# A change to a kernel

A Trainium2 kernel in raw Bass. Each change is traced through the code before it is run; then its result is given, and at the end why.

## The inputs

From the reference program:

~~~python
kernel_name = 'mk_adaln_d1_jaxref_r4_33bfbf'
_drawn_inputs = setup_inputs
def setup_inputs(seed: int=0):
    np.random.seed(seed)
    _w = jnp.asarray
    def _L0_attn_setup():
        import jax, jax.numpy as jnp
        import numpy as np
        EPS = 1.1920929e-07
        def _rms(x):
            return x * jax.lax.rsqrt(jnp.mean(x * x, axis=-1, keepdims=True) + EPS)
        key = jax.random.key(seed)
        k0, k1, k2, k3 = jax.random.split(key, 4)
        B, S, D, DFF = (4, 512, 512, 2048)
        x = jax.random.normal(k0, (B, S, D), dtype=jnp.float32)
        w_qkv = jax.random.normal(k1, (3 * D, D), dtype=jnp.float32) * 0.02
        w_swiglu = jax.random.normal(k2, (2 * DFF, D), dtype=jnp.float32) * 0.02
        w_out = jax.random.normal(k3, (D, DFF), dtype=jnp.float32) * 0.02
        return {'x': x, 'w_qkv': w_qkv, 'w_swiglu': w_swiglu, 'w_out': w_out}
    _L0_attn_in = _L0_attn_setup()
    def _L0_ffn_setup():
        import jax, jax.numpy as jnp
        import numpy as np
        K = 2
        def gelu(v):
            return jax.nn.gelu(v, approximate=False)
        key = jax.random.key(seed)
        ks = jax.random.split(key, 10)
        B, S, D, H, E = (4, 512, 512, 256, 8)
        SH = 2 * H
        u = lambda k_, shape, b: jax.random.uniform(k_, shape, jnp.float32, -b, b)
        return {'x': jax.random.normal(ks[0], (B, S, D), jnp.float32), 'gate_w': u(ks[1], (D, E), 1.0 / D), 'w1': u(ks[2], (E, D, H), 1.0 / D), 'b1': u(ks[3], (E, H), 1.0 / np.sqrt(D)), 'w2': u(ks[4], (E, H, D), 1.0 / H), 'b2': u(ks[5], (E, D), 1.0 / np.sqrt(H)), 'shared_w1': u(ks[6], (D, SH), 1.0 / D), 'shared_b1': u(ks[7], (SH,), 1.0 / np.sqrt(D)), 'shared_w2': u(ks[8], (SH, D), 1.0 / SH), 'shared_b2': u(ks[9], (D,), 1.0 / np.sqrt(SH))}
    _L0_ffn_in = _L0_ffn_setup()
    _L0_c = _w((lambda *s: np.random.randn(*s).astype(np.float32) * 0.05)(2, 512))
    _L0_wmod = _w((lambda *s: np.random.randn(*s).astype(np.float32) * 0.05)(512, 6 * 512) * 512 ** (-0.5))
    _d = {'L0_attn_x': _L0_attn_in['x'], 'L0_attn_w_qkv': _L0_attn_in['w_qkv'], 'L0_attn_w_swiglu': _L0_attn_in['w_swiglu'], 'L0_attn_w_out': _L0_attn_in['w_out'], 'L0_ffn_gate_w': _L0_ffn_in['gate_w'], 'L0_ffn_w1': _L0_ffn_in['w1'], 'L0_ffn_b1': _L0_ffn_in['b1'], 'L0_ffn_w2': _L0_ffn_in['w2'], 'L0_ffn_b2': _L0_ffn_in['b2'], 'L0_ffn_shared_w1': _L0_ffn_in['shared_w1'], 'L0_ffn_shared_b1': _L0_ffn_in['shared_b1'], 'L0_ffn_shared_w2': _L0_ffn_in['shared_w2'], 'L0_ffn_shared_b2': _L0_ffn_in['shared_b2'], 'L0_c': _L0_c, 'L0_wmod': _L0_wmod}
    _x0 = _d['L0_attn_x']
    _d['L0_attn_x'] = jax.random.normal(jax.random.fold_in(jax.random.key(seed), 1), (2, 2048, 512), dtype=_x0.dtype)
    del _x0
    return _d
def setup_inputs(seed=0):
    import zlib
    import numpy as np
    out = dict(_drawn_inputs(seed))
    spreads = {}
    factors = {'L0_attn_w_qkv': 8.0,
     'L0_attn_w_swiglu': 8.0,
     'L0_attn_w_out': 8.0,
     'L0_ffn_gate_w': 170.887,
     'L0_ffn_w1': 200.0,
     'L0_ffn_b1': 200.0,
     'L0_ffn_w2': 187.852,
     'L0_ffn_b2': 200.0,
     'L0_ffn_shared_w1': 200.0,
     'L0_ffn_shared_b1': 200.0,
     'L0_ffn_shared_w2': 200.0,
     'L0_ffn_shared_b2': 200.0}
    for name, (base, spread) in spreads.items():
        noise = np.random.default_rng([zlib.crc32(name.encode()), seed]).standard_normal(out[name].shape)
        drawn = base * np.exp(spread * noise) if base else spread * noise
        out[name] = jnp.asarray(drawn.astype(out[name].dtype))
    for name, factor in factors.items():
        out[name] = (out[name] * factor).astype(out[name].dtype)
    return out
~~~

## The kernel

This version passes the check below. Parts that the changes do not touch are left out, as marked.

~~~python
from collections import namedtuple
from contextlib import ExitStack
import math
import concourse.bass as bass
from concourse import mybir
F32 = mybir.dt.float32
F32R = mybir.dt.float32r
I32 = mybir.dt.int32
U32 = mybir.dt.uint32
ALU = mybir.AluOpType
ACT = mybir.ActivationFunctionType
AX_X = mybir.AxisListType.X
P = 128
TT = 512
LN_EPS = 1e-05
W_EPS = 1e-06
# ... lines 17 to 22 left out
KB = 1024
BASE = 16512
SIZE = 212832
V_SA, V_CA, V_GA, V_SB, V_CB, V_GB = range(6)
MOD_ORDER = (V_CA, V_SA, V_GA, V_SB, V_CB, V_GB)
def build(nc, x_tok, c, wmod, w_qkv, w_swi, w_sh, w_exp, b1s, b1r, b2p, b2s, gate_w, ident, tri, rank, tokid, ebase,
          thr, jota, steps, dues, jcol_in, list0, zrows, out):
    N, D = x_tok.shape
    NT = N // TT
    NC = D // P
    NB_SEQ = c.shape[1] // NC
    T_SEQ = NT // NB_SEQ
    E = gate_w.shape[1] // NC
    NSUB = TT // P
    NG = N // P
    G_SEQ = NG // NB_SEQ
# ... lines 39 to 46 left out
    MOE_W = w_sh.shape[2]
    NSLOT = (2 * N + E * (P - 1)) // P
# ... lines 49 to 56 left out
    E_PLACE = (32, 48, 64, 80, 0, 16, 96, 112)
# ... lines 58 to 65 left out
    mod_dram = nc.dram_tensor("mod_rows", (6, NB_SEQ, D), F32, kind="Internal").ap()
    ctx = ExitStack()
    with ctx:
        def at(name, kb, shape, dt=F32):
            return nc.alloc_sbuf_tensor_at(name, shape, dt, offset=BASE + int(kb * KB))
        def sem(name):
            return ctx.enter_context(nc.semaphore(name))
        def sems(suffix, names):
            return namedtuple("Sems", names)(*[sem(f"{n}_{suffix}") for n in names.split()])
# ... lines 75 to 77 left out
        e_t, W_t, kv_sum, den_t = [[at(f"{n}{i}", 4 * k + 2 * i, [P, D]) for i in range(2)]
# ... lines 79 to 81 left out
        w_t, kv_t = [[at(f"{n}{i}", 24 + 4 * k + 2 * i, [P, D]) for i in range(2)] for k, n in enumerate(("w_t", "kv_t"))]
# ... lines 83 to 99 left out
        xr = at("xr", 164, [P, 2 * NSUB, D])
        xc_hi = at("xc_hi", 180, [P, 2, D], F32R)
        xc_lo = at("xc_lo", 184, [P, 2, D], F32R)
        gain_a = [at(f"gain_a{q}", 188 + 4 * q, [P, D]) for q in range(NB_SEQ)]
        shift_a = [at(f"shift_a{q}", 190 + 4 * q, [P, D]) for q in range(NB_SEQ)]
        junk = [at(f"junk{i}", 200 + 2 * i, [P, D]) for i in range(2)]
# ... lines 106 to 112 left out
        ga_t = [at(f"ga_t{q}", 192 + 2 * q, [P, D]) for q in range(NB_SEQ)]
# ... lines 114 to 153 left out
        tri_t = sm("tri_t", [P, P])
        ident_t = sm("ident_t", [P, P])
        tab_at = small[0]
        tab = nc.alloc_sbuf_tensor_at("tab", [P, 2, NSLOT], I32, offset=BASE + tab_at)
        c_t = sm("c_t", [P, NC * NB_SEQ])
        c_e = sm("c_e", [P, NC * NB_SEQ])
# ... lines 160 to 165 stand in the diff
        r2_a = sm("r2_a", [P, 2, NSUB])
        ms_a = sm("ms_a", [P, 2, 2])
        sd_a = sm("sd_a", [P, 2, 2])
        rk_a = sm("rk_a", [P, 2, 2])
        u_a = sm("u_a", [P, 2])
        a_a = sm("a_a", [P, 2])
# ... lines 172 to 201 left out
        bank = [ctx.enter_context(nc.psum_tensor(f"bank{i}", [P, TT], F32)) for i in range(8)]
        b_qk, b_x = bank[6], bank[7]
# ... lines 204 to 210 left out
        set_ok = sem("set_ok")
        c_exp, c_silu = sem("c_exp"), sem("c_silu")
        mod_mm, mod_row, gain_ok, shift_ok = [sem(n) for n in ("mod_mm", "mod_row", "gain_ok", "shift_ok")]
        mod_st = sem("mod_st")
        x0_in, xa_in, x_in, r_in = sem("x0_in"), sem("xa_in"), sem("x_in"), sem("r_in")
        r_st, x1_st, out_st = sem("r_st"), sem("x1_st"), sem("out_st")
# ... lines 217 to 223 stand in the diff
        n2 = sems("norm_2", "h_ok x1_ok tr_ok hT_ok logit_mm rows_ok lt_mm d_ok th_ok mask_ok rk_mm pos_ok gt_ok gt_tr gr_ok "
                         "cnt_mm tab_ok")
        lst_st = sem("lst_st")
        b_in, tb_in, gs_in = sem("b_in"), sem("tb_in"), sem("gs_in")
        b2_ok, g_st = sem("b2_ok"), sem("g_st")
# ... lines 229 to 236 left out
        rt = sems("routed", "tr_ok xh_ok xl_ok up u1_ok u_ok gl_ok gt_ok gh_ok gl_lo dn og_ok gr_ok o_ok")
        PASS = {"b": 0, "c": 1, "s": 2}
# ... lines 239 to 244 left out
        def piece_of(i):
# ... lines 246 to 254 left out
            at_ = E_PLACE[e] * KB // 4 + part * 2 * MOE_W
            both = w_all[:, at_:at_ + 2 * MOE_W].rearrange("p (m k n) -> p m k n", k=2, n=n)
            return w_exp[e, part], both[:, :, 0, :], both[:, :, 1, :], MOE_W
        def part_of(h):
            k, two = h // 2, slice(h % 2 * 2, h % 2 * 2 + 2)
            cols = slice(k * D, (k + 1) * D)
            return raw_q[:, two, cols], w_blk[:, 1 + two.start:1 + two.stop, 0, cols], w_blk[:, 1 + two.start:1 + two.stop, 1, cols]
        SP_PIECES = 8
        def norm_bank(u):
            return b_x if u < LAST else bank[6]
        block = ctx.enter_context(nc.Block())
        @block.sync
        def _(sp):
# ... lines 268 to 276 left out
            def load_wmod(k):
                sp.dma_start(wmod_t[k % 3][:, :], wmod[MOD_ORDER[k]]).then_inc(wmod_in[k % 3], 16)
            def store_mod(k):
                sp.wait_ge(mod_row, k - 1)
                sp.dma_start(mod_dram[MOD_ORDER[k]], wmod_t[k % 3][0:NB_SEQ, 0:D]).then_inc(mod_st, 16)
            def store_y(g):
                sp.wait_ge(a.y_ok, g + 1)
# ... lines 284 to 289 left out
            load_wmod(0)
            load_wmod(1)
            sp.dma_start(xr[:, 0:1, :], rows_of(0)).then_inc(x0_in, 16)
            for dst, src in ((ident_t, ident), (tri_t, tri)):
                sp.dma_start(dst[:, :], src).then_inc(turn_in, 16)
            load_part(0)
            sp.dma_start(xr[:, 1:NSUB, :], rows_of(1, NSUB - 1)).then_inc(xa_in, 16)
            load_part(1)
            load_part(2)
# ... lines 299 to 318 stand in the diff
                    store_mod(g)
                if g == 3:
                    sp.wait_ge(mod_st, 16 * (2 * NB_SEQ + 2))
                    load_wmod(5)
                if g in (5, 6, 8, 10):
# ... lines 324 to 329 left out
                if g == NG - 4:
                    sp.wait_ge(mod_st, 16 * (2 * NB_SEQ + 4))
# ... lines 332 to 335 left out
            def load_bcast(dst, v, q):
                sp.dma_start(dst[:, :], mod_dram[v, q:q + 1, :].broadcast_to([P, D])).then_inc(bc_in, 16)
# ... lines 338 to 344 left out
            store_y(NG - 2)
            sp.wait_ge(a.tr_ok, NG)
            load_r(x_tok, 0)
            sp.wait_ge(a.rk_ok, NG)
            load_bcast(ga_t[0], V_GA, 0)
            load_bcast(ga_t[1], V_GA, 1)
            load_bcast(a1_t, V_CA, 0)
            load_bcast(b1_t, V_SA, 0)
            store_y(NG - 1)
            next_x("b", 1)
            for t in range(NT):
                nxt = ("b", t + 2) if t + 2 < NT else ("c", t + 2 - NT)
                next_x(*nxt)
                if t == T_SEQ - 1:
                    sp.wait_ge(r0_ok, NSUB * T_SEQ)
                    load_bcast(a1_t, V_CA, 1)
                    load_bcast(b1_t, V_SA, 1)
# ... lines 362 to 368 left out
            def second_norm_out(u):
                for g in range(NSUB):
                    sp.wait_ge(n2.h_ok, NSUB * u + g + 1)
# ... lines 372 to 380 left out
            def load_gain(q):
                sp.dma_start(gbs_t[q][:, :], mod_dram[V_GB, q:q + 1, :].broadcast_to([P, D])).then_inc(gs_in, 16)
# ... lines 383 to 452 left out
        def _(pool):
# ... lines 454 to 476 left out
            pool.wait_ge(a.mm, 3 * NG)
# ... lines 478 to 480 left out
            pool.wait_ge(y_st, 16 * NG)
# ... lines 482 to 520 left out
            def gather(j):
                if j >= NR:
                    pool.wait_ge(rt.tr_ok, j - NR + 1)
# ... lines 524 to 526 left out
            def scatter(j):
# ... lines 528 to 532 left out
                pool.indirect_dma_start(
                    out, bass.IndirectOffsetOnAxis(ap=ids_t[:, j:j + 1], axis=0), o_t[j % NO][:, :], None,
                    compute_op=ALU.add).then_inc(sc_st[j % NA], 16)
# ... lines 536 to 566 left out
        def _(pe):
# ... lines 568 to 581 left out
            def modulate(dst, k, lhs):
# ... lines 583 to 586 left out
                ins.then_inc(mod_mm, 1)
            bank_w, bank_e, bank_kv, bank_h = bank[0:4]
            def turn_group(g):
                pe.wait_ge(a.h_ok, g + 1)
                if g > 0:
                    pe.wait_ge(a.lo_ok, g)
                if 3 <= g < 7:
                    pe.wait_ge(mod_row, g - 2)
                for m in range(NC):
                    ins = nc.tensor.transpose(bank_h[:, m * P:(m + 1) * P], xr[:, g % (2 * NSUB), m * P:(m + 1) * P],
                                              ident_t[:, :])
                ins.then_inc(a.tr_ok, 1)
            def project(g, k):
                i = 3 * g + k
                if k == 0:
                    pe.wait_ge(a.lo_ok, g + 1)
                if i >= 4:
                    g4, k4 = (i - 4) // 3, (i - 4) % 3
                    if k4 == 2:
                        pe.wait_ge(a.kv_ok, g4 + 1)
                    else:
                        pe.wait_ge(a.we_ok, 2 * g4 + k4 + 1)
                for m in range(NC):
                    if g == 0 and m % 2 == 0:
                        pe.wait_ge(part_ok, 2 * k + m // 2 + 1)
                    tok = slice(m * P, (m + 1) * P)
                    ins = by_tokens(bank[4 + i % 4][:, :], xc_hi[:, g % 2, tok], xc_lo[:, g % 2, tok],
                                    w_blk[:, 1 + m, :, :], k * D, m == 0, m == NC - 1)
                ins.then_inc(a.mm, 1)
            def sums(g):
                pe.wait_ge(a.we_ok, 2 * g + 2)
                if g > 0:
                    pe.wait_ge(a.den_ok, g)
                for m in range(NC):
                    at_ = slice(m * P, (m + 1) * P)
                    ins = nc.tensor.transpose(bank_w[:, at_], w_t[g % 2][:, at_], ident_t[:, :])
                ins.then_inc(a.cum, 1)
                for m in range(NC):
                    at_ = slice(m * P, (m + 1) * P)
                    ins = nc.tensor.transpose(bank_e[:, at_], e_t[g % 2][:, at_], ident_t[:, :])
                ins.then_inc(a.cum, 1)
                pe.wait_ge(a.kv_ok, g + 1)
                if g > 0:
# ... lines 630 to 636 stand in the diff
            pe.wait_ge(c_silu, 2)
            modulate(bank[0][:, :], 0, same_rows(0))
            modulate(bank[1][:, :], 1, same_rows(0))
            pe.wait_ge(turn_in, 32)
            turn_group(0)
            for g in range(NG):
                project(g, 0)
                if g == 1:
                    pe.wait_ge(gain_ok, 1)
                    modulate(bank[0][:, :], 1, same_rows(1))
                if 0 < g and g + 1 < NG:
                    turn_group(g + 1)
                project(g, 1)
                if g == 0:
                    modulate(bank[2][:, :], 0, same_rows(1))
# ... lines 652 to 654 left out
                if g == 1:
                    pe.wait_ge(gain_ok, NB_SEQ)
                    pe.wait_ge(shift_ok, NB_SEQ)
# ... lines 658 to 660 left out
                if 1 <= g < 5:
                    pe.wait_ge(a.lo_ok, g + 2)
                    modulate(bank_h[0:NB_SEQ, :], g + 1, lambda m: c_t[:, m * NB_SEQ:(m + 1) * NB_SEQ])
            def up2(p, t, s):
# ... lines 665 to 668 left out
                first = NC * (NT * PASS[p] + t) if s == 0 else None
                for half in range(2):
# ... lines 671 to 674 left out
                    from_x(bank[4 + o % 3][:, :], w, half * QKV_W, first if half == 0 else None).then_inc(f.up, 1)
            def up1(t, s):
# ... lines 677 to 681 left out
                from_x(bank[4 + s % 2][:, :], w_shr[:, s, :, :], 0, NC * (NT * PASS["s"] + t) if s == 0 else None).then_inc(f.up, 1)
            def down(p, t, s, w, col, nb):
# ... lines 684 to 686 left out
                for g in range(NSUB):
                    if s == 0:
                        if t > 0:
                            pe.wait_ge(f.ev_ok, NSUB * (t - 1) + g + 1)
                        elif p != "b":
                            pe.wait_ge(ffn["b" if p == "c" else "c"].ev_ok, NSUB * LAST + g + 1)
                        elif g == 0:
                            pe.wait_ge(a.den_ok, NG)
                            pe.wait_ge(a.sum_ok, NG)
# ... lines 696 to 705 left out
            def rows_to_hT(u, g):
                pe.wait_ge(n2.h_ok, NSUB * u + g + 1)
# ... lines 708 to 711 left out
                ins.then_inc(n2.tr_ok, 1)
# ... lines 713 to 724 left out
            def ranks_of(u):
                pe.wait_ge(n2.mask_ok, u + 1)
                at_ = norm_bank(u)[:, 0:NSUB * E]
                nc.tensor.matmul(at_, tri_t[:, :], mask[:, :, :], start=True, stop=False)
                nc.tensor.matmul(at_, mean_w[:, :], prev[:, :, :], start=False, stop=True).then_inc(n2.rk_mm, 1)
# ... lines 730 to 734 left out
            pe.wait_ge(a.kv_ok, NG - 1)
            pe.wait_ge(a.we_ok, 2 * NG)
# ... lines 737 to 763 left out
            def slot_rows(j):
# ... lines 765 to 770 left out
                ins.then_inc(rt.tr_ok, 1)
# ... lines 772 to 869 left out
        def _(act):
            nc.scalar.preload_act_table_set(EXP_LN_SET)
            act.wait_ge(c_in, 16)
            nc.scalar.activation(c_e[:, :], c_t[:, :], ACT.Exp, scale=-1.0).then_inc(c_exp, 1)
            n_chain = [0]
            def then(ins):
                n_chain[0] += 1
                ins.then_inc(act_chain, 1)
                act.wait_ge(act_chain, n_chain[0])
            def split(ready, count):
                act.wait_ge(ready, count)
                for m in range(NC):
                    nc.scalar.activation(ch(x_hi, m), ch(x_t, m), ACT.Copy).then_inc(xh_ok, 1)
            def weights_hi(h):
                raw_, hi, _ = part_of(h)
                act.wait_ge(part_in[h // 2], 16)
                ins = nc.scalar.activation(hi, raw_, ACT.Copy).then_inc(part_hi, 1)
# ... lines 887 to 889 left out
            def take_shift(q):
                act.wait_ge(mod_mm, 2 * (q + 1))
                nc.scalar.activation(shift_a[q][:, :], bank[1 if q == 0 else 0][:, :], ACT.Copy).then_inc(shift_ok, 1)
            def columns_hi(g):
                act.wait_ge(a.tr_ok, g + 1)
                if g >= 2:
                    act.wait_ge(a.mm, 3 * (g - 1))
                nc.scalar.activation(xc_hi[:, g % 2, :], bank[3][:, :], ACT.Copy).then_inc(a.hi_ok, 1)
            def square_h(g):
                act.wait_ge(a.h_ok, g + 1)
                act.wait_ge(a.sq_ok, g)
                nc.scalar.activation(junk[0][:, :], xr[:, g % (2 * NSUB), :], ACT.Square,
                                     accum_out=ss_a[:, g // NSUB % 2, g % NSUB:g % NSUB + 1]).then_inc(a.sq_ok, 1)
            def seed_spread(t, first=0, end=NSUB):
                act.wait_ge(a.va_ok, t + 1 if (t, first) == (0, 0) else t + 2)
                then(nc.scalar.activation(sv_a[:, 0, first:end], va_a[:, t % 2, first:end], ACT.Ln))
                nc.scalar.activation(sv_a[:, 0, first:end], sv_a[:, 0, first:end], ACT.Exp, scale=-0.5).then_inc(a.sv_ok, 1)
            def seed_root(t):
                act.wait_ge(a.sq_ok, NSUB * (t + 1))
                act.wait_ge(a.r_ok, t)
                then(nc.scalar.activation(sv_a[:, 1, :], ss_a[:, t % 2, :], ACT.Ln, bias=eps_rms, scale=1.0 / D))
                nc.scalar.activation(sv_a[:, 1, :], sv_a[:, 1, :], ACT.Exp, scale=-0.5).then_inc(a.ss_ok, 1)
            def square(g, k):
                i = 3 * g + k
                act.wait_ge(a.mm, i + 1)
                act.wait_ge(a.ms_ok, 2 * g + k)
                nc.scalar.activation(junk[1][:, :], bank[4 + i % 4][:, :], ACT.Square,
                                     accum_out=ms_a[:, g % 2, k:k + 1]).then_inc(a.ms_ok, 1)
            def seed(g):
                act.wait_ge(a.ms_ok, 2 * g + 2)
                act.wait_ge(a.r_ok, g // NSUB + 1)
                then(nc.scalar.activation(sd_a[:, g % 2, :], ms_a[:, g % 2, :], ACT.Ln, bias=eps_rms,
                                          scale=r2_a[:, g // NSUB % 2, g % NSUB:g % NSUB + 1]))
                nc.scalar.activation(sd_a[:, g % 2, :], sd_a[:, g % 2, :], ACT.Exp, scale=-0.5).then_inc(a.seed_ok, 1)
            def exponential(g, k, dst):
                i = 3 * g + k
                act.wait_ge(a.rk_ok, g + 1)
                if g >= 2:
                    act.wait_ge(a.cum, 3 * (g - 2) + k + 1)
# ... lines 929 to 947 stand in the diff
                then(nc.scalar.activation(rec_t[:, :], den_t[g % 2][:, :], ACT.Ln, scale=SEED_SCALE))
                nc.scalar.activation(rec_t[:, :], rec_t[:, :], ACT.Exp, scale=-1.0,
                                     bias=seed_shift).then_inc(a.rec_ok, 1)
            def take_row(k):
                act.wait_ge(mod_mm, k + 3)
                nc.scalar.activation(wmod_t[k % 3][0:NB_SEQ, 0:D], bank[3][0:NB_SEQ, :], ACT.Copy).then_inc(mod_row, 1)
            seed_spread(0, 0, 1)
# ... lines 955 to 960 left out
            seed_spread(0, 1, NSUB)
            weights_hi(4)
            weights_hi(5)
            square_h(0)
            for g in range(NG):
                square(g, 0)
                if g + 1 < NG:
                    columns_hi(g + 1)
                if g == 0:
                    for n in range(1, NSUB):
                        square_h(n)
                    seed_root(0)
# ... lines 973 to 985 stand in the diff
                exponential(g, 1, e_t)
# ... lines 987 to 994 stand in the diff
                    split(x_in, 16)
            def block_bc(p, t, s):
                f = ffn[p]
                act.wait_ge(f.up, 2 * (NB * t + s) + 1)
                nc.scalar.activation(act_t[:, s % 2, :], bank[4 + 2 * s % 3][:, :], ACT.Silu).then_inc(f.act_ok, 1)
                act.wait_ge(f.s_ok, NB * t + s + 1)
                nc.scalar.activation(s_hi[:, s % 3, :], s_t[:, s % 2, :], ACT.Copy).then_inc(f.sh_ok, 1)
            def block_s(t, s):
# ... lines 1003 to 1006 left out
                nc.scalar.activation(s_t[:, s % 2, :], bank[4 + s % 2][:, :], ACT.Gelu,
                                     bias=b1s_t[:, s:s + 1]).then_inc(f.act_ok, 1)
# ... lines 1009 to 1011 left out
                nc.scalar.activation(s_hi[:, (NB_S * t + s) % 3, :], s_t[:, s % 2, :], ACT.Copy).then_inc(f.sh_ok, 1)
            def take_hT(u, g):
                act.wait_ge(n2.tr_ok, NSUB * u + g + 1)
# ... lines 1015 to 1017 left out
                nc.scalar.activation(rows(hT)[:, :, g * P:(g + 1) * P],
                                     norm_bank(u)[:, :].rearrange("p (m n) -> p m n", m=NC), ACT.Copy).then_inc(n2.hT_ok, 1)
            def take_logits(u):
                act.wait_ge(n2.logit_mm, u + 1)
                nc.scalar.activation(lg_rows[:, :], norm_bank(u)[0:E, :], ACT.Copy).then_inc(n2.rows_ok, 1)
            def take_gates(u):
# ... lines 1024 to 1026 left out
                nc.scalar.activation(gr_t[:, :], norm_bank(u)[0:GK, :], ACT.Copy).then_inc(n2.gr_ok, 1)
            def tanh(u):
                act.wait_ge(n2.d_ok, u + 1)
                nc.scalar.activation(th[:, :], m1[:, :], ACT.Tanh, scale=0.5).then_inc(n2.th_ok, 1)
            nc.scalar.preload_act_table_set(SILU_SET)
            for p in "bc":
                for t in range(NT):
                    for s in range(NB):
# ... lines 1035 to 1041 stand in the diff
                            if t >= 2 and s == 1:
                                tanh(t - 2)
                            if t >= 2 and s == 3:
                                take_gates(t - 2)
                            if 4 <= s < 8:
                                take_hT(t - 1, s - 4)
# ... lines 1048 to 1054 left out
            def take_gin(t):
# ... lines 1056 to 1060 left out
                nc.scalar.activation(gin[t % 2][:, :], graw[:, :], ACT.Copy).then_inc(gin_ok, 1)
# ... lines 1062 to 1085 left out
            bank_x, bank_g = bank[4:6], bank[0:2]
            def slot_x(j):
                act.wait_ge(rt.tr_ok, j + 1)
                if j >= 2:
                    act.wait_ge(rt.up, j - 1)
                nc.scalar.activation(xT_hi[:, j % 2, :], bank_x[j % 2][:, :], ACT.Copy).then_inc(rt.xh_ok, 1)
# ... lines 1092 to 1096 left out
            def slot_g(j):
# ... lines 1098 to 1100 left out
                nc.scalar.activation(gT_hi[:, j % 2, :], bank_g[j % 2][:, 0:H], ACT.Copy).then_inc(rt.gh_ok, 1)
            def slot_o(j):
# ... lines 1103 to 1105 left out
                nc.scalar.activation(p_t[j % 2][:, :], bank_o[j % 2][:, :], ACT.Copy,
                                     scale=gate_t[:, j:j + 1]).then_inc(rt.og_ok, 1)
            bank_o = bank[2:4]
# ... lines 1109 to 1123 left out
        def _(dve):
            nc.vector.memset(eps_ln, LN_EPS)
            nc.vector.memset(eps_rms, RMS_EPS)
            nc.vector.memset(seed_shift, math.log(SEED_SCALE))
            nc.vector.memset(mean_w[:, :], 1.0).then_inc(set_ok, 1)
            n_chain = [0]
            def then(ins):
                n_chain[0] += 1
                ins.then_inc(dve_chain, 1)
                dve.wait_ge(dve_chain, n_chain[0])
            dve.wait_ge(c_exp, 1)
            then(nc.vector.tensor_scalar(c_e[:, :], c_e[:, :], 1.0, None, ALU.add))
# ... lines 1136 to 1138 left out
            nc.vector.tensor_copy(c_b[:, :, :], c_t[:, :].rearrange("p (k o) -> p k o", o=1).broadcast_to(
                [P, NC * NB_SEQ, P])).then_inc(c_silu, 1)
# ... lines 1141 to 1152 left out
            def take_gain(q):
                dve.wait_ge(mod_mm, 1 + 2 * q)
                nc.vector.tensor_scalar(gain_a[q][:, :], bank[2 * q][:, :], 1.0, None, ALU.add).then_inc(gain_ok, 1)
            def statistics(g):
                if g == 0:
                    dve.wait_ge(x0_in, 16)
                else:
# ... lines 1160 to 1168 stand in the diff
                step = sqv[:, 0:dst.shape[1]]
                then(nc.vector.tensor_tensor(step, seed_, seed_, ALU.mult))
                then(nc.vector.scalar_tensor_tensor(out=step, in0=step, scalar=-0.5, in1=of, op0=ALU.mult, op1=ALU.mult))
                then(nc.vector.scalar_tensor_tensor(out=dst, in0=step, scalar=1.5, in1=seed_, op0=ALU.add, op1=ALU.mult))
            def spread(t, first=0, end=NSUB):
                dve.wait_ge(a.sv_ok, t + 1 if (t, first) == (0, 0) else t + 2)
                dve.wait_ge(a.va_ok, t + 1 if (t, first) == (0, 0) else t + 2)
                one_step(rs_a[:, t % 2, first:end], sv_a[:, 0, first:end], va_a[:, t % 2, first:end])
            def norm(g):
                t, n = g // NSUB, g % NSUB
                q = t // T_SEQ
                row = xr[:, g % (2 * NSUB), :]
                dve.wait_ge(gain_ok, q + 1)
                then(nc.vector.scalar_tensor_tensor(out=row, in0=row, scalar=mv_a[:, t % 2, n, 0:1], in1=gain_a[q][:, :],
                                                    op0=ALU.subtract, op1=ALU.mult))
                if g > 0:
                    dve.wait_ge(shift_ok, q + 1)
                    shift(g)
            def shift(g):
                t, n = g // NSUB, g % NSUB
                row = xr[:, g % (2 * NSUB), :]
                by = shift_a[t // T_SEQ] if g > 0 else bank[1]
                nc.vector.scalar_tensor_tensor(out=row, in0=row, scalar=rs_a[:, t % 2, n:n + 1], in1=by[:, :],
                                               op0=ALU.mult, op1=ALU.add).then_inc(a.h_ok, 1)
            def roots(t):
                dve.wait_ge(a.sq_ok, NSUB * (t + 1))
                pair = r_pair[:, t % 2, :, :]
                then(nc.vector.tensor_scalar(var_t[:, :], ss_a[:, t % 2, :], 1.0 / D, RMS_EPS, ALU.mult, ALU.add))
                dve.wait_ge(a.ss_ok, t + 1)
                one_step(rstd[:, :], sv_a[:, 1, :], var_t[:, :])
                nc.vector.tensor_copy(pair[:, :, 0], rstd[:, :])
                then(nc.vector.tensor_scalar(pair[:, :, 1], rstd[:, :], -1.0, None, ALU.mult))
                nc.vector.scalar_tensor_tensor(out=r2_a[:, t % 2, :], in0=rstd[:, :], scalar=1.0 / D, in1=rstd[:, :],
                                               op0=ALU.mult, op1=ALU.mult).then_inc(a.r_ok, 1)
            def columns_lo(g):
                dve.wait_ge(a.hi_ok, g + 1)
                nc.vector.tensor_tensor(xc_lo[:, g % 2, :], bank[3][:, :], xc_hi[:, g % 2, :].bitcast(F32),
                                        ALU.subtract).then_inc(a.lo_ok, 1)
            def scales(g):
                t, n = g // NSUB, g % NSUB
                dve.wait_ge(a.r_ok, t + 1)
                dve.wait_ge(a.ms_ok, 2 * g + 2)
                then(nc.vector.tensor_scalar(u_a[:, :], ms_a[:, g % 2, :], r2_a[:, t % 2, n:n + 1], RMS_EPS, ALU.mult,
                                             ALU.add))
                dve.wait_ge(a.seed_ok, g + 1)
# ... lines 1214 to 1218 left out
                nc.vector.scalar_tensor_tensor(out=rk_a[:, g % 2, :], in0=b_a[:, :], scalar=1.5, in1=y0_a[:, :],
                                               op0=ALU.add, op1=ALU.mult).then_inc(a.rk_ok, 1)
            def k_times_v(g):
                t, n = g // NSUB, g % NSUB
                dve.wait_ge(a.mm, 3 * g + 3)
                dve.wait_ge(a.we_ok, 2 * g + 1)
                if g >= 2:
                    dve.wait_ge(a.cum, 3 * (g - 1))
                nc.vector.scalar_tensor_tensor(out=kv_t[g % 2][:, :], in0=bank[4 + (3 * g + 2) % 4][:, :],
                                               scalar=r_pair[:, t % 2, n, 0:1], in1=w_t[g % 2][:, :], op0=ALU.mult,
                                               op1=ALU.mult).then_inc(a.kv_ok, 1)
            def in_chunks(t):
                return t[:, :].rearrange("p (c n) -> p c n", c=NC)
            def denominator(g):
                dve.wait_ge(a.cum, 3 * g + 1)
                dve.wait_ge(a.den_ok, g)
                for m in range(NC):
                    at_ = slice(m * P, (m + 1) * P)
                    from_ = W_EPS if g % G_SEQ == 0 else W_t[(g - 1) % 2][:, (m + 1) * P - 1:(m + 1) * P]
                    ins = nc.vector.tensor_tensor_scan(W_t[g % 2][:, at_], bank[0][:, at_], tri_t[:, :], from_, ALU.add,
                                                       ALU.bypass)
                then(ins)
# ... lines 1241 to 1246 stand in the diff
                if g >= 3:
                    dve.wait_ge(y_st, 16 * (g - 2))
                y = y_t[g % 3][:, :]
                n_chain[0] += 1
                nc.vector.tensor_tensor(den_t[g % 2][:, :], den_t[g % 2][:, :], rec_t[:, :], ALU.mult).then_inc(dve_chain, 1)
                then(nc.vector.tensor_tensor(y, kv_sum[g % 2][:, :], rec_t[:, :], ALU.mult))
                nc.vector.scalar_tensor_tensor(out=y, in0=den_t[g % 2][:, :], scalar=2.0, in1=y, op0=ALU.subtract,
                                               op1=ALU.mult, reverse0=True).then_inc(a.y_ok, 1)
            then(statistics(0))
            deviations(0, 0, 1)
            spread(0, 0, 1)
            take_gain(0)
            norm(0)
            weights_lo(0)
            dve.wait_ge(mod_mm, 2)
# ... lines 1262 to 1266 left out
            for g in range(1, NSUB):
                ins = statistics(g)
# ... lines 1269 to 1272 left out
            spread(0, 1, NSUB)
            norm(1)
            columns_lo(1)
            norm(2)
            norm(3)
            roots(0)
            scales(0)
            for m in range(NSUB):
                ins = statistics(NSUB + m)
            then(ins)
            deviations(1)
            take_gain(1)
            for g in range(1, NG):
                t, n = g // NSUB + 1, g % NSUB
                k_times_v(g - 1)
                if g >= 2:
# ... lines 1289 to 1315 stand in the diff
                f = ffn[p]
                dve.wait_ge(f.up, 2 * (NB * t + s) + 2)
                dve.wait_ge(f.act_ok, NB * t + s + 1)
                nc.vector.tensor_tensor(s_t[:, s % 2, :], act_t[:, s % 2, :], bank[4 + (2 * s + 1) % 3][:, :],
                                        ALU.mult).then_inc(f.s_ok, 1)
# ... lines 1321 to 1323 left out
            def token_stats():
# ... lines 1325 to 1327 left out
                for g in range(NSUB):
                    ins = nc.vector.bn_aggr(mv[:, g, :], stat[:, g, :])
                then(ins)
                then(nc.vector.tensor_scalar(var_t[:, :], mv[:, :, 1], LN_EPS, None, ALU.add))
                then(nc.vector.tensor_scalar(half_t[:, :], var_t[:, :].bitcast(I32), 1, None, ALU.logical_shift_right))
                then(nc.vector.tensor_scalar(rstd[:, :].bitcast(I32), half_t[:, :], -1.0, float(RSQRT_MAGIC),
                                             ALU.mult, ALU.add))
                for _ in range(3):
# ... lines 1336 to 1338 left out
                    then(nc.vector.scalar_tensor_tensor(out=rstd[:, :], in0=sqv[:, :], scalar=1.5, in1=rstd[:, :],
                                                        op0=ALU.add, op1=ALU.mult))
# ... lines 1341 to 1353 left out
            def rows_for_c(q):
                dve.wait_ge(bc_in, 16 * (10 + 4 * q))
                fix_gain(gb_t, tmp[0])
                then(nc.vector.tensor_scalar(cb1[:, :], cb1[:, :], 1.0, None, ALU.add))
                then(nc.vector.tensor_tensor(gbb[:, :], gbb[:, :], gb_t[:, :], ALU.mult))
            def first_residual(t, g):
# ... lines 1360 to 1363 left out
                then(nc.vector.tensor_tensor(r_t[:, g, :], r_t[:, g, :], b1_t[:, :], ALU.add))
                nc.vector.tensor_tensor(r_t[:, g, :], r_t[:, g, :], z[:, :], ALU.add).then_inc(r0_ok, 1)
            def gain_and_add(f, t, gain):
                before = n_chain[0]
                for g in range(NSUB + 1):
# ... lines 1369 to 1374 left out
                    if g >= 1:
                        dve.wait_ge(dve_chain, before + g)
                        nc.vector.tensor_tensor(r_t[:, g - 1, :], r_t[:, g - 1, :], tmp[(g - 1) % 2][:, :],
                                                ALU.add).then_inc(f.ev_ok, 1)
# ... lines 1379 to 1385 left out
            def second_norm(u, g):
                if u > 0:
                    dve.wait_ge(hr_st, 16 * NSUB * u)
                    dve.wait_ge(n2.tr_ok, NSUB * (u - 1) + g + 1)
# ... lines 1390 to 1392 left out
                nc.vector.tensor_tensor(h, h, sbb[:, :], ALU.add).then_inc(n2.h_ok, 1)
                nc.vector.tensor_tensor(r_t[:, g, :], r_t[:, g, :], gbb[:, :], ALU.add).then_inc(n2.x1_ok, 1)
# ... lines 1395 to 1421 left out
            def positions(u):
# ... lines 1423 to 1429 left out
                at_ = pos_f[:, NSUB * u:NSUB * (u + 1), :]
# ... lines 1431 to 1437 left out
                nc.vector.tensor_copy(pos[:, :], at_.rearrange("p s k -> p (s k)")).then_inc(n2.pos_ok, 1)
# ... lines 1439 to 1466 left out
            def slots_of_experts():
# ... lines 1468 to 1475 left out
                then(nc.vector.tensor_tensor_scan(cum_e[:, :], nt_e[:, :], nt_e[:, :], 0.0, ALU.add, ALU.bypass))
# ... lines 1477 to 1483 left out
            def places():
                for k, first in enumerate((E_PLACE[0] * KB // 4, 0)):
# ... lines 1486 to 1488 left out
                    then(nc.vector.tensor_scalar(tab_f[:, 2 + k, :], tab_f[:, 2 + k, :], float(first), None, ALU.add))
# ... lines 1490 to 1495 left out
                then(nc.vector.scalar_tensor_tensor(out=m1[:, 0:1], in0=m1[:, 0:1], scalar=float(REGION // P),
                                                    in1=jcol[:, 0:1], op0=ALU.mult, op1=ALU.add))
# ... lines 1498 to 1504 left out
            def order_of_additions():
                dve.wait_ge(tb_in, 16)
                first, last = [b_x[0:1, (2 + k) * P:(2 + k) * P + NSLOT] for k in range(2)]
                for d in range(1, NA):
                    due, meet, meet_2 = due_t[:, d - 1, d:], meet_t[:, d:], meet_t2[:, d:]
                    then(nc.vector.tensor_copy(meet, first[:, d:]))
                    then(nc.vector.tensor_tensor(meet, meet, last[:, 0:NSLOT - d], ALU.is_le))
                    then(nc.vector.tensor_copy(meet_2, first[:, 0:NSLOT - d]))
                    then(nc.vector.tensor_tensor(meet_2, meet_2, last[:, d:], ALU.is_le))
                    then(nc.vector.tensor_tensor(meet, meet, meet_2, ALU.mult))
                    then(nc.vector.scalar_tensor_tensor(out=due, in0=meet, scalar=16.0, in1=due, op0=ALU.mult,
                                                        op1=ALU.add))
                nc.vector.tensor_scalar(due_t[:, :, :], due_t[:, :, :], 16, None, ALU.add).then_inc(due_ok, 1)
# ... lines 1518 to 1521 left out
                                        ALU.subtract).then_inc(b2_ok, 1)
            for p in "bc":
                for t in range(NT):
                    for s in range(NB):
                        block_bc(p, t, s)
# ... lines 1527 to 1532 stand in the diff
                            if t == T_SEQ and s == 2:
                                rows_for_b(1)
                            if s == 2:
                                dve.wait_ge(r_in, 16 * (t + 1))
                                token_stats()
# ... lines 1538 to 1546 left out
            bank_x, bank_u, bank_g, bank_o = bank[4:6], bank[6:8], bank[0:2], bank[2:4]
# ... lines 1548 to 1567 left out
            for t in range(NT):
                for s in range(NB_S):
# ... lines 1570 to 1584 left out
                    if (t, s) == (3, 1):
                        positions(LAST)
                        then(nc.vector.tensor_tensor(prev[:, 0, :], prev[:, 3, :], mask[:, 3, :], ALU.add))
# ... lines 1588 to 1601 left out
            def slot_u(j, e):
# ... lines 1603 to 1606 left out
                nc.vector.tensor_tensor(u, bank_u[j % 2][:, 0:H], b1r_t[:, bass.ds(e, H)],
                                        ALU.add).then_inc(rt.u1_ok, 1)
                dve.wait_ge(rt.u1_ok, j + 1)
                nc.vector.tensor_tensor(u, u, bank_u[j % 2][:, H:2 * H], ALU.add).then_inc(rt.u_ok, 1)
            def last_shared(g):
                nc.vector.tensor_tensor(late_rows[g][:, :], bank[g][:, :], gbs_t[1][:, :], ALU.mult).then_inc(left, 1)
            def last_residual(g):
                dve.wait_ge(left, g + 1)
                nc.vector.tensor_tensor(r_t[:, g, :], r_t[:, g, :], late_rows[g][:, :],
                                        ALU.add).then_inc(ffn["s"].ev_ok, 1)
# ... lines 1617 to 1622 left out
            def slot_o(j):
                if j >= 1:
                    dve.wait_ge(rt.o_ok, j)
                nc.vector.scalar_tensor_tensor(out=gb_row[:, :], in0=gbd_t[:, :], scalar=late_t[:, j:j + 1],
                                               in1=gbs_t[0][:, :], op0=ALU.mult, op1=ALU.add).then_inc(rt.gr_ok, 1)
# ... lines 1628 to 1662 left out
def kernel(**inputs):
# ... lines 1664 to 1667 left out
    B, S, D = x.shape
    nc_, n = D // P, B * S
    E, _, H = inputs["L0_ffn_w1"].shape
# ... lines 1671 to 1690 left out
    first = [32 * KB // 4 + e * 4096 for e in range(4)] + [0, 4096] + [96 * KB // 4, 112 * KB // 4]
# ... lines 1692 to 1727 left out
~~~

## The check

Each version is built for the chip and then run in the instruction-level simulator with its race detector on. The run must end, and the outputs must be finite and agree with the reference within bounds. A version can fail by a data race, a semaphore race, a deadlock, NaN or inf, wrong values, a read of memory that it has not written, or a refusal by the build. The simulator fills memory that was never written with NaN and refuses most reads of bytes that still belong to an earlier tile. The race detector takes semaphore waits and drains, with what follows from them, as order. Queue order serves between TensorE's matmuls and transposes, except in the row-tile case below; on another engine it does not order a compute instruction's write after an earlier compute instruction's read, whatever the distance. It also counts as data races, when nothing orders them, two engines on one PSUM bank and 32-partition quadrant, reads included; two matmuls from different row tiles of one tiling mode into one bank and quadrant; and two Pool instructions in which different Q7 cores both read or both write the same 16 partitions, the cores being counted from each operand's start partition. A wait on an engine's compute instruction covers its earlier compute instructions. Most reads of SBUF or PSUM bytes last written under another tensor's name are refused, padding included.

## Change 1, to the kernel above

~~~diff
--- before.py
+++ after.py
@@ -160,6 +160,7 @@
         stat_a = sm("stat_a", [P, 2, NSUB, 6])
         mv_a = sm("mv_a", [P, 2, NSUB, 2])
         rs_a = sm("rs_a", [P, 2, NSUB])
+        sum_t = at("sum_t", 199.125, [P, 2])
         va_a, sv_a = [at(n, 199 + i / 16, [P, 2, NSUB]) for i, n in enumerate(("va_a", "sv_a"))]
         ss_a = sm("ss_a", [P, 2, NSUB])
         r_pair = sm("r_pair", [P, 2, NSUB, 2])
@@ -217,7 +218,7 @@
         xh_ok, xl_ok = sem("xh_ok"), sem("xl_ok")
         y_st, hT_st, pad_st = sem("y_st"), sem("hT_st"), sem("pad_st")
         hr_st = sem("hr_st")
-        a = sems("first", "h_ok va_ok sv_ok sq_ok ss_ok r_ok tr_ok hi_ok lo_ok mm ms_ok seed_ok rk_ok we_ok kv_ok cum den_ok sum_ok rec_ok y_ok")
+        a = sems("first", "h_ok mv_ok va_ok sv_ok sq_ok ss_ok r_ok tr_ok hi_ok lo_ok mm ms_ok seed_ok rk_ok we_ok kv_ok cum den_ok sum_ok rec_ok y_ok")
         act_chain, pool_chain, dve_chain = sem("act_chain"), sem("pool_chain"), sem("dve_chain")
         ffn = {p: sems(p, "up act_ok s_ok sh_ok sl_ok dn ev_ok") for p in "bcs"}
         bc_in, r0_ok = sem("bc_in"), sem("r0_ok")
@@ -299,20 +300,21 @@
             load_wmod(2)
             sp.wait_ge(xa_in, 16)
             sp.dma_start(xr[:, NSUB:2 * NSUB, :], rows_of(NSUB, NSUB)).then_inc(xa_in, 16)
-            sp.wait_ge(gain_ok, NB_SEQ)
-            sp.wait_ge(shift_ok, NB_SEQ)
-            for q in range(NB_SEQ):
-                sp.dma_start(mod_dram[V_CA, q:q + 1, :], gain_a[q][0:1, :]).then_inc(mod_st, 16)
-                sp.dma_start(mod_dram[V_SA, q:q + 1, :], shift_a[q][0:1, :]).then_inc(mod_st, 16)
-            sp.wait_ge(mod_mm, 4)
-            load_wmod(3)
-            load_wmod(4)
             for g in range(NG):
                 if g + 2 * NSUB < NG:
                     sp.wait_ge(a.tr_ok, g + 1)
                     sp.wait_ge(xa_in, 16 * (2 + g))
                     sp.dma_start(xr[:, g % (2 * NSUB):g % (2 * NSUB) + 1, :],
                                  rows_of(g + 2 * NSUB)).then_inc(xa_in, 16)
+                if g == 1:
+                    sp.wait_ge(gain_ok, NB_SEQ)
+                    sp.wait_ge(shift_ok, NB_SEQ)
+                    for q in range(NB_SEQ):
+                        sp.dma_start(mod_dram[V_CA, q:q + 1, :], gain_a[q][0:1, :]).then_inc(mod_st, 16)
+                        sp.dma_start(mod_dram[V_SA, q:q + 1, :], shift_a[q][0:1, :]).then_inc(mod_st, 16)
+                    sp.wait_ge(mod_mm, 4)
+                    load_wmod(3)
+                    load_wmod(4)
                 if g >= 2:
                     store_y(g - 2)
                 if 2 <= g < 6:
@@ -630,7 +632,7 @@
                     pe.wait_ge(a.sum_ok, g)
                 for m in range(NC):
                     at_ = slice(m * P, (m + 1) * P)
-                    ins = nc.tensor.matmul(bank_kv[:, at_], kv_t[g % 2][:, at_], tri_t[:, :], start=True, stop=True)
+                    ins = nc.tensor.transpose(bank_kv[:, at_], kv_t[g % 2][:, at_], ident_t[:, :])
                 ins.then_inc(a.cum, 1)
             def same_rows(q):
                 return lambda m: c_b[:, m * NB_SEQ + q, :]
@@ -929,19 +931,17 @@
                     act.wait_ge(a.kv_ok, g - 1)
                 nc.scalar.activation(dst[g % 2][:, :], bank[4 + i % 4][:, :], ACT.Exp,
                                      scale=rk_a[:, g % 2, k:k + 1]).then_inc(a.we_ok, 1)
-            def sum_kv(g):
-                act.wait_ge(a.cum, 3 * (g + 1))
-                act.wait_ge(a.sum_ok, g)
-                if g >= 2:
-                    act.wait_ge(a.y_ok, g - 1)
-                if g % G_SEQ == 0:
-                    ins = nc.scalar.activation(kv_sum[g % 2][:, :], bank[2][:, :], ACT.Copy)
-                else:
-                    for m in range(NC):
-                        at_ = slice(m * P, (m + 1) * P)
-                        ins = nc.scalar.activation(kv_sum[g % 2][:, at_], bank[2][:, at_], ACT.Identity,
-                                                   bias=kv_sum[(g - 1) % 2][:, (m + 1) * P - 1:(m + 1) * P])
-                ins.then_inc(a.sum_ok, 1)
+            def spread_of(g):
+                t, n = g // NSUB, g % NSUB
+                row, mean_, var_ = xr[:, g % (2 * NSUB), :], mv_a[:, t % 2, n, 0:1], mv_a[:, t % 2, n, 1:2]
+                act.wait_ge(xa_in, 16 * (g - 2 * NSUB + 3))
+                act.wait_ge(a.h_ok, NSUB * (t - 1))
+                act.wait_ge(a.sq_ok, g - NSUB)
+                then(nc.scalar.activation(junk[0][:, :], row, ACT.Copy, accum_out=sum_t[:, 0:1]))
+                then(nc.scalar.activation(mean_, sum_t[:, 0:1], ACT.Copy, scale=1.0 / D))
+                then(nc.scalar.activation(sum_t[:, 1:2], sum_t[:, 0:1], ACT.Copy, scale=-1.0 / (D * math.sqrt(D))))
+                nc.scalar.activation(junk[0][:, :], row, ACT.Square, scale=1.0 / math.sqrt(D), bias=sum_t[:, 1:2],
+                                     accum_out=var_).then_inc(a.mv_ok, 1)
             def reciprocal(g):
                 act.wait_ge(a.den_ok, g + 1)
                 act.wait_ge(a.y_ok, g)
@@ -973,13 +973,14 @@
                 if g == 1:
                     take_shift(1)
                 t, n = g // NSUB + 1, g % NSUB
-                if t < NT and n == 0 and g > 0:
-                    seed_spread(t)
-                if t < NT and n in (1, 2):
-                    square_h(NSUB * t + 2 * n - 2)
-                    square_h(NSUB * t + 2 * n - 1)
-                    if n == 2:
-                        seed_root(t)
+                if g == 2:
+                    square_h(NSUB)
+                if 2 <= g < NG - NSUB + 1:
+                    square_h(g + NSUB - 1)
+                if g > 0 and n == 0:
+                    seed_root(g // NSUB)
+                    if t < NT:
+                        seed_spread(t)
                 square(g, 1)
                 seed(g)
                 exponential(g, 0, w_t)
@@ -987,8 +988,9 @@
                 if g == 0:
                     seed_spread(1)
                 if g >= 1:
-                    sum_kv(g - 1)
                     reciprocal(g - 1)
+                if g + 2 * NSUB < NG:
+                    spread_of(g + 2 * NSUB)
                 if 1 <= g < 5:
                     take_row(g + 1)
                 if g == NG - 2:
@@ -1035,7 +1037,6 @@
                         block_bc(p, t, s)
                         if (p, t, s) == ("b", 0, 1):
                             nc.scalar.preload_act_table_set(EXP_LN_SET)
-                            sum_kv(NG - 1)
                             reciprocal(NG - 1)
                             nc.scalar.preload_act_table_set(SILU_SET)
                         if p == "c" and t >= 1:
@@ -1160,9 +1161,12 @@
                     dve.wait_ge(xa_in, 16 * (1 if g < NSUB else 2 if g < 2 * NSUB else g - 2 * NSUB + 3))
                 return nc.vector.bn_stats(stat_a[:, g // NSUB % 2, g % NSUB, :], xr[:, g % (2 * NSUB), :])
             def deviations(t, first=0, end=NSUB):
-                for n in range(first, end):
-                    ins = nc.vector.bn_aggr(mv_a[:, t % 2, n, :], stat_a[:, t % 2, n, :])
-                then(ins)
+                if t < 2:
+                    for n in range(first, end):
+                        ins = nc.vector.bn_aggr(mv_a[:, t % 2, n, :], stat_a[:, t % 2, n, :])
+                    then(ins)
+                else:
+                    dve.wait_ge(a.mv_ok, NSUB * (t - 1))
                 nc.vector.tensor_scalar(va_a[:, t % 2, first:end], mv_a[:, t % 2, first:end, 1], LN_EPS, None,
                                         ALU.add).then_inc(a.va_ok, 1)
             def one_step(dst, seed_, of):
@@ -1241,6 +1245,17 @@
                 dve.wait_ge(a.cum, 3 * g + 2)
                 nc.vector.scalar_tensor_tensor(out=den_t[g % 2][:, :], in0=bank[1][:, :], scalar=1.0, in1=W_t[g % 2][:, :],
                                                op0=ALU.add, op1=ALU.mult).then_inc(a.den_ok, 1)
+            def sum_kv(g):
+                dve.wait_ge(a.cum, 3 * (g + 1))
+                dve.wait_ge(a.sum_ok, g)
+                if g >= 2:
+                    dve.wait_ge(a.y_ok, g - 1)
+                for m in range(NC):
+                    at_ = slice(m * P, (m + 1) * P)
+                    from_ = 0.0 if g % G_SEQ == 0 else kv_sum[(g - 1) % 2][:, (m + 1) * P - 1:(m + 1) * P]
+                    ins = nc.vector.tensor_tensor_scan(kv_sum[g % 2][:, at_], bank[2][:, at_], tri_t[:, :], from_, ALU.add,
+                                                       ALU.bypass)
+                ins.then_inc(a.sum_ok, 1)
             def quotient(g):
                 dve.wait_ge(a.rec_ok, g + 1)
                 dve.wait_ge(a.sum_ok, g + 1)
@@ -1289,27 +1304,21 @@
                     quotient(g - 2)
                 if g == NG - 1:
                     split(0)
-                if t < NT:
-                    if n == 0:
-                        for m in range(2, NSUB):
-                            ins = statistics(NSUB * t + m)
-                        then(ins)
+                if n == 0:
+                    roots(g // NSUB)
+                    if t < NT:
                         deviations(t)
-                    elif n < 3:
-                        if n == 1:
-                            spread(t)
-                        norm(NSUB * t + 2 * n - 2)
-                        norm(NSUB * t + 2 * n - 1)
-                    else:
-                        if t + 1 < NT:
-                            for m in range(2):
-                                ins = statistics(NSUB * (t + 1) + m)
-                            then(ins)
-                        roots(t)
                 if g + 1 < NG:
                     columns_lo(g + 1)
                 scales(g)
                 denominator(g - 1)
+                sum_kv(g - 1)
+                if t < NT:
+                    if n == 0 or t == 1 and n == 1:
+                        spread(t)
+                    if g == 1:
+                        norm(NSUB)
+                    norm(g + NSUB)
             k_times_v(NG - 1)
             quotient(NG - 2)
             def block_bc(p, t, s):
@@ -1527,6 +1536,7 @@
                         if p == "b":
                             if t == 0 and s == 0:
                                 denominator(NG - 1)
+                                sum_kv(NG - 1)
                             if t == 0 and s == 2:
                                 quotient(NG - 1)
                                 rows_for_b(0)
~~~

### Trace

1. Hunks in order.
 - `sum_t` is added at 199.125 KB, 8 bytes.
 - Semaphore `mv_ok` is added.
 - SP: the waits on `gain_ok`, `shift_ok` and `mod_mm`, with their stores and `load_wmod(3)`/`load_wmod(4)`, move from before the loop to its `g == 1` turn.
 - PE: `bank_kv` (bank 2) is filled by a transpose instead of a matmul with `tri_t`.
 - ACT: `sum_kv` leaves and `spread_of` arrives (writes `junk[0]`, `sum_t`, `mv_a`). The `square_h` and `seed_root` turns move.
 - DVE: `deviations` uses `mv_ok` for t >= 2. `sum_kv` becomes a scan. `roots`, `spread` and `norm` are rescheduled.

2. Numbers. N = 4096, P = 128, D = 512, so NG = 32, NSUB = 4, NT = 8, T_SEQ = 4, G_SEQ = 16. `xr` has 8 row slots.

3. `sum_t` placement. `va_a` takes 32 bytes at 199 KB, `sv_a` 32 bytes at 199 KB + 64, and `sum_t` 8 bytes at 199 KB + 128. `junk[0]` starts at 200 KB, so nothing printed overlaps. `sum_t[:,0:1]` is written by `accum_out` before it is read, and each step but the last is wrapped in `then`.

4. The scan. Is transpose plus scan equal to the old matmul? `kv_t.T @ tri` gave running sums over tokens with features on partitions. Now bank 2 holds `kv_t` transposed, and the scan adds along tokens from `from_`, which is 0.0 at g % 16 == 0 and the last column of the previous `kv_sum` otherwise. The operands are one PSUM tensor and one SBUF tensor, as in `denominator`; the Trainium skill's PSUM page allows VectorE at most one tensor input from PSUM. Values agree.

5. `sum_kv` ordering. PE refills bank 2 after `pe.wait_ge(a.sum_ok, g)`. The scan waits `cum >= 3*(g + 1)`, its own `sum_ok`, and `y_ok >= g - 1`, which covers the `quotient(g-2)` read of the same slot. For g = 31, `y_ok >= 30` is met by `quotient(29)` in DVE turn 31. ACT's lost `cum` wait is not needed by `exponential`, which has its own. These lines close it.

6. DVE turns. `norm(g + NSUB)` runs rows 4 and 5 at g = 1, 6 at g = 2, 8 at g = 4, 31 at g = 27. `columns_lo(g+1)` needs only row g+1, already normed. `roots(1)` at g = 4 waits `sq_ok >= 8`; ACT reaches `square_h(7)` in its turn 4. No cycle here.

7. SP's moved waits. Before, `sp.wait_ge(shift_ok, NB_SEQ)` preceded every load in the loop. The second `shift_ok` comes from `take_shift(1)` in ACT turn 1, behind `square_h(0)` to `square_h(3)` on ACT. That wait ordered the refill of slots 0 to 3 after ACT's reads of them. Does anything replace it for g = 0?

8. The load at g = 0 writes `xr[:, 0:1, :]` after `sp.wait_ge(a.tr_ok, 1)` and `sp.wait_ge(xa_in, 32)`. `xa_in` counts only DMAs. `tr_ok` = 1 comes from `turn_group(0)`, whose waits are `turn_in` and `h_ok >= 1`; PE's earlier waits are `c_silu` and those inside `modulate`. ACT's `square_h(0)` reads `xr[:, 0, :]` after the same `h_ok >= 1`. PE and ACT are two independent readers, and SP waits for one of them.

9. Could a hidden line carry the order? `h_ok` = 1 needs `mod_mm` 1 and 2, which PE issues before `turn_group(0)`. `square_h(0)` therefore follows those modulates, and a PE wait for it in the hidden preamble could never be met. Between them and `turn_group(0)` only `turn_in` is waited for. On SP, hidden `load_part(2)` precedes `weights_hi(4)` (which waits `part_in[2]`), and that precedes `square_h(0)` on ACT, so `load_part` cannot wait for it either. All later SP lines up to the load are printed and have no ACT wait. The DMA write and the ACT read of slot 0 are unordered.

10. Later slots. For k >= 5, `square_h(k)` sits in ACT turn k-3, before `columns_hi(k-1)` in turn k-2, which `turn_group(k)` needs through `lo_ok`. For k = 4, `square_h(4)` comes after `columns_hi(3)` in turn 2, so `lo_ok` alone does not cover it. SP's earlier `store_y(1)` waits `y_ok >= 2`, hence `rec_ok >= 2` from ACT turn 2 after `square_h(4)`. That one is ordered.

11. `spread_of`. For row 8 (ACT turn 0) it waits `xa_in >= 48`, `h_ok >= 4` and `sq_ok >= 4`; all can be met, since load 0 now precedes SP's `shift_ok` wait. The `mv_a` slot is free once tile t-2's norms are done, which `h_ok` shows.

12. For row 9 (ACT turn 1) it waits `act.wait_ge(a.sq_ok, g - NSUB)`, that is 5. Only `square_h(0)` to `square_h(3)` have run. `square_h(NSUB)` is under `if g == 2`, later in ACT's own queue. From turn 2 on the count fits (g + 4 on both sides); at turn 1 it is short by one. ACT then stops for ever at `spread_of(9)`.

13. Weighing. There are two faults. The hang at `spread_of(9)` falls in ACT turn 1. The unordered pair on `xr` slot 0 is met earlier: the load is SP's first in the loop, and `square_h(0)` runs before ACT turn 0. Both accesses execute before ACT reaches the stuck wait, and no semaphore chain joins them on any schedule. The forecast is a data race reported first, with the deadlock as the close alternative should races be reported only after the run.

Verdict before the run: it fails with a data race (chance of passing: 2 in 100).

### Result

The version failed with a data race.

~~~text
RaceCondition: Single-core race (core 0)
WRITE(xr_90) without proper synchronization with prior op READ(xr_90) which is Activation instruction #14, but this WRITE is only synchronized with Activation instructions through #4. The current op is SDMA packets on HWDGE queue of SP (qSPDynamicHW) engines 0,1,2,3,4,5,6,7,8,9,10,11,12,13,14,15 (#12 on engine 0).
Prior Instruction I-18586 : ACT Activation wait:S[sq_ok_first]>=0 out=[dt.float32@junk0_97_set:[[512, 128], [1, 512]], dt.float32@ss_a_168_set:[[8, 128], [1, 1]]] in=[dt.float32@xr_90_set:[[4096, 128], [1, 512]], 0, 1, 0] func=ActivationFunctionType.Square  update:S[sq_ok_first]++1
Current Instruction I-230 :  SP DMACopy wait:S[xa_in]>=32 out=[dt.float32@xr_90_set:[[4096, 128], [1, 512]]] in=[dt.float32@x_tok_set+524288:[[512, 128], [1, 512]]] queue=qSPDynamicHW mode=Copy oob_is_err=True cce_op=AluOpType.bypass single_packet=False ant_dge_precooked=True  update:S[xa_in]+=16
~~~

## Trying a fix

Steps 7 to 9 found the race: the prior READ is ACT's `square_h(0)`, the WRITE is SP's load of row 8, which waits only `tr_ok` and `xa_in`. Row 9 has the same gap. Step 12 found the hang at `spread_of(9)`. The final `junk[0]` write of `spread_of` also lacks an order before the next `square_h`.

~~~diff
--- before.py
+++ after.py
@@ -304,4 +304,5 @@
                 if g + 2 * NSUB < NG:
                     sp.wait_ge(a.tr_ok, g + 1)
+                    sp.wait_ge(a.sq_ok, g + 1)
                     sp.wait_ge(xa_in, 16 * (2 + g))
                     sp.dma_start(xr[:, g % (2 * NSUB):g % (2 * NSUB) + 1, :],
@@ -937,5 +938,5 @@
                 act.wait_ge(xa_in, 16 * (g - 2 * NSUB + 3))
                 act.wait_ge(a.h_ok, NSUB * (t - 1))
-                act.wait_ge(a.sq_ok, g - NSUB)
+                act.wait_ge(a.sq_ok, g - NSUB - (1 if g == 2 * NSUB + 1 else 0))
                 then(nc.scalar.activation(junk[0][:, :], row, ACT.Copy, accum_out=sum_t[:, 0:1]))
                 then(nc.scalar.activation(mean_, sum_t[:, 0:1], ACT.Copy, scale=1.0 / D))
@@ -943,4 +944,5 @@
                 nc.scalar.activation(junk[0][:, :], row, ACT.Square, scale=1.0 / math.sqrt(D), bias=sum_t[:, 1:2],
                                      accum_out=var_).then_inc(a.mv_ok, 1)
+                act.wait_ge(a.mv_ok, g - 2 * NSUB + 1)
             def reciprocal(g):
                 act.wait_ge(a.den_ok, g + 1)
~~~

Each refill now follows its slot's square, which ACT issues without needing that refill. Row 9 asks for the four squares already issued; the other rows keep their exact counts. The `mv_ok` wait asks for 1 to 24, each just incremented, and orders `junk[0]` and `sum_t` reuse. Remaining risks are a left-out tensor at 199.125 KB, a left-out wait that closes a cycle with the new turns, or an error in the scan or variance values that the race hid. Chance of passing: 80 in 100.

The patched version passed the check.

The pass bears out both mended faults together, in the simulator only, not on a chip. The patch cures them. From `g == 2` the `sq_ok` wait repeats order already there. The closing `mv_ok` wait stops ACT from overlapping its next instruction with the Square's completion; no run tested it alone. "lacks an order before the next `square_h`" holds only from row 13: for rows 8 to 12 printed waits supply it, for 9 to 12 through `take_row` and `mod_row`.

## Why change 1 failed

A refill must be ordered after every reader of the slot, by the check's rule that semaphore waits make order. Before the change `sp.wait_ge(shift_ok, NB_SEQ)` stood ahead of the loop. Its second increment comes from `take_shift(1)` in ACT turn 1, behind `square_h(0)` to `square_h(3)`, so it protected slots 0 to 3. The `sq_ok` increment sits on the Square itself, so waiting for it is a real cure.

The second fault has its own rule: an engine's wait for its own semaphore may count only increments issued earlier in its queue, here four against five.

A chip can be harmed by the race too. The Trainium skill's architecture page says the engines run independently and meet only through semaphores, so the DMA may overwrite rows before they are squared, giving wrong `ss_a`; not run.

The trace in hindsight. Steps 7 to 9 decided the first fault: the moved `shift_ok` wait, two independent readers, and the elimination of left-out waits by showing that they could not be met.

Step 10 starts at slot 4 and leaves out slot 1, whose load also precedes SP's moved waits while `square_h(1)` runs in ACT turn 0. It is exposed too, wherever the left-out `turn_group(1)` stands: `columns_hi(1)`, ahead of `square_h(1)` on ACT, itself waits for `tr_ok` 2, so the load's waits on `tr_ok` and `xa_in` do not cover that square; not run alone. Slots 2 and 3 follow the moved `shift_ok` wait.

Step 12 holds when recounted, though the race stopped the run before the hang could show. The patched version asks for 4 at `spread_of(9)`, which the four squares of the preamble and turn 0 supply.

Step 11 checks the reuse of `mv_a` but not of `junk[0]`. In ACT turn g, from 6 on, `square_h(g + 3)` waits for the square of the turn before, which was issued ahead of `spread_of(g + 7)`; its printed waits do not reach that routine's last write. The closing `mv_ok` wait supplies that order. Whether the check would have reported the pair was not run.

To carry over. When a wait moves later on a DMA-issuing queue, list every engine that reads the buffers refilled before its new place, and find for each reader an order, direct or through other engines, that still places the refill after that read.
